# A change to a kernel

A Trainium2 kernel in raw Bass. Each change is traced through the code before it is run; then its result is given, and at the end why.

## The inputs

From the reference program:

~~~python
kernel_name = 'mk_cond_resid_d2_seqx_r2_609f6d'
_drawn_inputs = setup_inputs
def setup_inputs(seed: int=0):
    np.random.seed(seed)
    _w = jnp.asarray
    def _rec_inputs():
        import jax
        import jax.numpy as jnp
        _rk = jax.random.key(seed)
        x = -0.000125 + 0.9999 * jax.random.normal(jax.random.fold_in(_rk, 1), (2, 2048, 512), jnp.float32)
        _lenS = 2048 - jax.random.randint(jax.random.fold_in(_rk, 7), (2,), 0, max(1, 2048 // 4) + 1, jnp.int32)
        _lenS2 = 2048 - jax.random.randint(jax.random.fold_in(_rk, 8), (2,), 0, max(1, 2048 // 4) + 1, jnp.int32)
        cond_1024 = -0.00493535 + 1.00056 * jax.random.normal(jax.random.fold_in(_rk, 11), (2, 512), jnp.float32)
        return (x, cond_1024)
    x, cond_1024 = _rec_inputs()
    def _L0_cond_setup():
        import jax, jax.numpy as jnp
        import numpy as np
        N, T, D, H = (64, 256, 512, 512)
        key = jax.random.key(seed)
        k1, k2, k3, k4 = jax.random.split(key, 4)
        x = jax.random.normal(k1, (N, T, D), dtype=jnp.float32)
        h0 = jax.random.normal(k2, (N, H), dtype=jnp.float32)
        Wx = jax.random.normal(k3, (D, H), dtype=jnp.float32) / np.sqrt(D)
        Wh = jax.random.normal(k4, (H, H), dtype=jnp.float32) / np.sqrt(H)
        b = jnp.zeros((H,), dtype=jnp.float32)
        return {'x': x, 'h0': h0, 'Wx': Wx, 'Wh': Wh, 'b': b}
    _L0_cond_all = _L0_cond_setup()
    _L0_cond_in = {k: v for k, v in _L0_cond_all.items() if k in ('Wx', 'Wh', 'b')}
    del _L0_cond_all
    def _L1_cond_setup():
        import jax, jax.numpy as jnp
        import numpy as np
        N, T, D, H = (64, 256, 512, 512)
        key = jax.random.key(seed)
        k1, k2, k3, k4 = jax.random.split(key, 4)
        x = jax.random.normal(k1, (N, T, D), dtype=jnp.float32)
        h0 = jax.random.normal(k2, (N, H), dtype=jnp.float32)
        Wx = jax.random.normal(k3, (D, H), dtype=jnp.float32) / np.sqrt(D)
        Wh = jax.random.normal(k4, (H, H), dtype=jnp.float32) / np.sqrt(H)
        b = jnp.zeros((H,), dtype=jnp.float32)
        return {'x': x, 'h0': h0, 'Wx': Wx, 'Wh': Wh, 'b': b}
    _L1_cond_all = _L1_cond_setup()
    _L1_cond_in = {k: v for k, v in _L1_cond_all.items() if k in ('Wx', 'Wh', 'b')}
    del _L1_cond_all
    return {'x': x, 'cond_1024': cond_1024, 'L0_cond_Wx': _L0_cond_in['Wx'], 'L0_cond_Wh': _L0_cond_in['Wh'], 'L0_cond_b': _L0_cond_in['b'], 'L1_cond_Wx': _L1_cond_in['Wx'], 'L1_cond_Wh': _L1_cond_in['Wh'], 'L1_cond_b': _L1_cond_in['b']}
def setup_inputs(seed=0):
    import zlib
    import numpy as np
    out = dict(_drawn_inputs(seed))
    spreads = {'L0_cond_b': (0.0, 0.1), 'L1_cond_b': (0.0, 0.1)}
    factors = {'cond_1024': 3.199}
    for name, (base, spread) in spreads.items():
        noise = np.random.default_rng([zlib.crc32(name.encode()), seed]).standard_normal(out[name].shape)
        drawn = base * np.exp(spread * noise) if base else spread * noise
        out[name] = jnp.asarray(drawn.astype(out[name].dtype))
    for name, factor in factors.items():
        out[name] = (out[name] * factor).astype(out[name].dtype)
    return out
~~~

## The kernel

This version passes the check below.

~~~python
import concourse.bass as bass
from concourse import mybir
from contextlib import ExitStack
def residual_rnn_pair(nc, x_t, cond_t, wx0, wh0, b0, wx1, wh1, b1, out_t):
    fp32 = mybir.dt.float32
    fp16 = mybir.dt.float16
    ALU = mybir.AluOpType
    ACT = mybir.ActivationFunctionType
    AX = mybir.AxisListType
    P = 128
    D = wx0.shape[0]
    M = D // P
    B = cond_t.shape[1] // M
    U = 16
    CW = M * U * B
    C = x_t.shape[1] // CW
    S = 2
    HI, LO = 0, 1
    NW = 32
    H = 2
    V = 8
    PARTS = (slice(0, 12), slice(12, U))
    BANK = 512
    GROUP = U * S * B
    MH = M // H
    L = (0, 1)
    WSCALE = 4096.0
    BPARTS = 3
    STORES = [32, 32, 32, 16, 8, 4, 2, 1, 1]
    assert sum(STORES) == C
    B_STEPS = 3 * BPARTS - 1
    W_BLOCKS = [(kind, k) for kind in ("x", "h") for k in range(M)]
    assert len(W_BLOCKS) + BPARTS < U
    wx, wh, bias = (wx0, wx1), (wh0, wh1), (b0, b1)
    with ExitStack() as ctx:
        def sb(name, shape, dt):
            return ctx.enter_context(nc.sbuf_tensor(name, shape, dt))
        def sem(name):
            return ctx.enter_context(nc.semaphore(name))
        def per_layer(make, name, *args):
            return [make(f"{name}{l}", *args) for l in L]
        X = sb("X", [P, C * CW], fp32)
        cond = sb("cond", [P, M * B], fp32)
        w_f32 = {(kind, l): sb(f"w_f32_{kind}{l}", [P, M, D], fp32) for l in L for kind in ("x", "h")}
        w_part = {(kind, l): sb(f"w_part_{kind}{l}", [P, M, S, D], fp16) for l in L for kind in ("x", "h")}
        b_f32 = per_layer(sb, "b_f32_", [P, P], fp32)
        b_rest = per_layer(sb, "b_rest_", [P, P], fp32)
        b_tmp = per_layer(sb, "b_tmp_", [P, P], fp16)
        b_part = per_layer(sb, "b_part_", [P, P], fp16)
        b_select = sb("b_select", [P, M, U, B], fp16)
        x_part = per_layer(sb, "x_part_", [P, M, U, S, B], fp16)
        h_wide = per_layer(sb, "h_wide_", [P, M, NW], fp16)
        h_part = [h[:, :, 0:S * B].rearrange("p m (s b) -> p m s b", s=S) for h in h_wide]
        h_chunk = per_layer(sb, "h_chunk_", [P, M, U, B], fp32)
        z_sum = per_layer(sb, "z_sum_", [P, M, B], fp32)
        banks = ctx.enter_context(nc.psum_tensor("banks", [P, (H + 1) * len(L) * BANK], fp32))
        def z_bank(l, h):
            return (l * (H + 1) + H * h) * BANK
        def xw_bank(l):
            return (l * (H + 1) + 1) * BANK
        def xw_at(l, m):
            return xw_bank(l) + m * GROUP
        def z_terms(l, h, u):
            first, second = sorted((z_bank(l, h), xw_at(l, h * MH) + u * S * B))
            return bass.AP(banks, first, [[(H + 1) * len(L) * BANK, P], [GROUP, MH], [1, B],
                                         [second - first, 2], [B, S]])
        cond_loaded = sem("cond_loaded")
        x_first_loaded = sem("x_first_loaded")
        x_rest_loaded = sem("x_rest_loaded")
        b_loaded = per_layer(sem, "b_loaded_")
        wx_loaded = [[sem(f"wx_loaded_{l}_{h}") for h in range(H)] for l in L]
        wh_loaded = [[sem(f"wh_loaded_{l}_{h}") for h in range(H)] for l in L]
        zeroed = sem("zeroed")
        select_step = sem("select_step")
        wx_hi = per_layer(sem, "wx_hi_")
        wh_hi = per_layer(sem, "wh_hi_")
        wx_ready = per_layer(sem, "wx_ready_")
        wh_ready = per_layer(sem, "wh_ready_")
        b_step = sem("b_step")
        h0_hi = sem("h0_hi")
        x_hi = per_layer(sem, "x_hi_")
        x_ready = sem("x_ready")
        proj_done = per_layer(sem, "proj_done_")
        z_ready = per_layer(sem, "z_ready_")
        sum_ready = per_layer(sem, "sum_ready_")
        tanh_done = per_layer(sem, "tanh_done_")
        h_ready = per_layer(sem, "h_ready_")
        h_used = per_layer(sem, "h_used_")
        pool_waited = sem("pool_waited")
        stored = sem("stored")
        def half(h):
            return slice(h * MH, (h + 1) * MH)
        def halves(c, u, h):
            return c * (H * U) + (H * u + h + 1)
        def x_splits(l, c):
            if isinstance(c, int) and (l, c) == (0, 0):
                return 1
            return 3 * c + (-1, 4)[l]
        def used(c, part):
            return (c + 1) * len(PARTS) + part + 1
        block = ctx.enter_context(nc.Block())
        FIRST = 2 * CW
        @block.sync
        def _(sp):
            def load_weights(kind, l, w, loaded):
                for h in range(H):
                    sp.dma_start(w_f32[kind, l][:, half(h), :],
                                 w[l].rearrange("(k p) n -> p k n", p=P)[:, half(h), :]).then_inc(loaded[l][h], 16)
            def load_bias(l):
                for part in range(BPARTS):
                    sp.dma_start(b_f32[l][32 * part:32 * part + M, :],
                                 bias[l].rearrange("(m p) -> m p", p=P)).then_inc(b_loaded[l], 16)
            load_weights("x", 0, wx, wx_loaded)
            sp.dma_start(X[:, 0:FIRST], x_t[:, 0:FIRST]).then_inc(x_first_loaded, 16)
            sp.wait_ge(zeroed, 1)
            load_bias(0)
            sp.dma_start(cond[:, :], cond_t).then_inc(cond_loaded, 16)
            load_weights("h", 0, wh, wh_loaded)
            load_bias(1)
            load_weights("x", 1, wx, wx_loaded)
            load_weights("h", 1, wh, wh_loaded)
            sp.dma_start(X[:, FIRST:], x_t[:, FIRST:]).then_inc(x_rest_loaded, 16)
            c = 0
            for n in STORES:
                sp.wait_ge(h_used[1], used(c + n - 1, len(PARTS) - 1))
                sp.dma_start(out_t[:, c * CW:(c + n) * CW], X[:, c * CW:(c + n) * CW]).then_inc(stored, 16)
                c += n
            sp.wait_ge(stored, 16 * len(STORES))
        @block.gpsimd
        def _(pool):
            nc.gpsimd.memset(b_select[:, :, :, :], 0.0).then_inc(select_step, 1)
            for part in range(BPARTS):
                pool.wait_ge(select_step, part + 1)
                nc.gpsimd.affine_select(out=b_select[:, :, :, :], in_=b_select[:, :, :, :], compare_op=ALU.not_equal,
                                        fill=WSCALE, base=-32 * part, pattern=[[-1, M], [0, U], [0, B]],
                                        channel_multiplier=1).then_inc(select_step, 1)
            def chunk(c):
                return X[:, bass.ds(c * CW, CW)].rearrange("p (m u b) -> p m u b", m=M, u=U)
            def wait_apart(what, value):
                pool.wait_ge(what, value)
                pool.sem_inc(pool_waited, 1)
            def split_x0(c):
                nc.gpsimd.tensor_copy(x_part[0][:, :, :, HI, :], chunk(c)).then_inc(x_hi[0], 1)
                wait_apart(x_hi[0], c + 1)
                nc.gpsimd.tensor_tensor(x_part[0][:, :, :, LO, :], chunk(c), x_part[0][:, :, :, HI, :],
                                        ALU.subtract).then_inc(x_ready, 1)
            def add_states(l, c, part):
                now = PARTS[part]
                nc.gpsimd.tensor_tensor(chunk(c)[:, :, now, :], chunk(c)[:, :, now, :], h_chunk[l][:, :, now, :],
                                        ALU.add).then_inc(h_used[l], 1)
            def split_x1(c, part):
                now = PARTS[part]
                wait_apart(tanh_done[0], c * (H * U) + H * now.stop)
                nc.gpsimd.tensor_tensor(x_part[1][:, :, now, HI, :], chunk(c)[:, :, now, :], h_chunk[0][:, :, now, :],
                                        ALU.add).then_inc(x_hi[1], 1)
                add_states(0, c, part)
                wait_apart(h_used[0], used(c, part))
                wait_apart(x_hi[1], c * len(PARTS) + part + 1)
                nc.gpsimd.tensor_tensor(x_part[1][:, :, now, LO, :], chunk(c)[:, :, now, :], x_part[1][:, :, now, HI, :],
                                        ALU.subtract).then_inc(x_ready, 1)
            def turn(c, split0=True, layer0=True, layer1=True):
                if split0:
                    wait_apart(proj_done[0], c + 1)
                    split_x0(c + 1)
                if layer0:
                    if not isinstance(c, int) or c >= 1:
                        wait_apart(proj_done[1], c)
                    for part in range(len(PARTS)):
                        split_x1(c, part)
                if layer1:
                    for part, now in enumerate(PARTS):
                        wait_apart(tanh_done[1], (c - 1) * (H * U) + H * now.stop)
                        add_states(1, c - 1, part)
            for l in L:
                pool.sem_inc(h_used[l], len(PARTS))
            pool.wait_ge(x_first_loaded, 16)
            split_x0(0)
            pool.wait_ge(cond_loaded, 16)
            pool.wait_ge(zeroed, 1)
            start = cond[:, :].rearrange("p (m b) -> p m b", m=M)
            for l in L:
                nc.gpsimd.tensor_copy(h_part[l][:, :, HI, :], start).then_inc(h0_hi, 1)
            for l in L:
                pool.wait_ge(h0_hi, l + 1)
                for h in range(H):
                    nc.gpsimd.tensor_tensor(h_part[l][:, half(h), LO, :], start[:, half(h), :],
                                            h_part[l][:, half(h), HI, :], ALU.subtract).then_inc(h_ready[l], 1)
            turn(0, layer1=False)
            pool.wait_ge(x_rest_loaded, 16)
            with pool.Fori(1, C - 1) as c:
                turn(c)
            turn(C - 1, split0=False)
            turn(C, split0=False, layer0=False)
        @block.scalar
        def _(act):
            def convert_weights(l, kind, k):
                loaded, done = (wx_loaded, wx_hi) if kind == "x" else (wh_loaded, wh_hi)
                if k % MH == 0:
                    act.wait_ge(loaded[l][k // MH], 16)
                nc.scalar.activation(w_part[kind, l][:, k, HI, :], w_f32[kind, l][:, k, :], ACT.Copy,
                                     scale=WSCALE).then_inc(done[l], 1)
            for kind, k in W_BLOCKS:
                convert_weights(0, kind, k)
            def step(l, c, u):
                for part, now in enumerate(PARTS):
                    if u == now.start:
                        act.wait_ge(h_used[l], used(c - 1, part))
                for h in range(H):
                    act.wait_ge(sum_ready[l], halves(c, u, h))
                    nc.scalar.activation(h_part[l][:, half(h), HI, :], z_sum[l][:, half(h), :], ACT.Tanh,
                                         scale=1.0 / WSCALE)
                    nc.scalar.activation(h_chunk[l][:, half(h), u, :], z_sum[l][:, half(h), :], ACT.Tanh,
                                         scale=1.0 / WSCALE).then_inc(tanh_done[l], 1)
            for u in range(U):
                step(0, 0, u)
                if u < len(W_BLOCKS):
                    convert_weights(1, *W_BLOCKS[u])
            with act.Fori(1, C) as c:
                for u in range(U):
                    step(0, c, u)
                    step(1, c - 1, u)
            for u in range(U):
                step(1, C - 1, u)
        @block.vector
        def _(dve):
            for l in L:
                nc.vector.memset(b_f32[l][:, :], 0.0)
                nc.vector.memset(b_part[l][:, :], 0.0)
                last = nc.vector.memset(h_wide[l][:, :, :], 0.0)
            last.then_inc(zeroed, 1)
            def split_bias(l, part):
                step = l * B_STEPS + 3 * part
                if part == 0:
                    dve.wait_ge(b_loaded[l], 16 * BPARTS)
                rest = b_rest[l] if part else b_f32[l]
                if part:
                    dve.wait_ge(b_step, step)
                nc.vector.tensor_copy(b_tmp[l][:, :], rest[:, :]).then_inc(b_step, 1)
                dve.wait_ge(b_step, step + 1)
                rows = slice(32 * part, 32 * part + M)
                nc.vector.tensor_copy(b_part[l][rows, :], b_tmp[l][rows, :]).then_inc(b_step, 1)
                if part < BPARTS - 1:
                    nc.vector.tensor_tensor(b_rest[l][:, :], rest[:, :], b_tmp[l][:, :],
                                            ALU.subtract).then_inc(b_step, 1)
            def split_weights(l, kind, k):
                hi, done = (wx_hi, wx_ready) if kind == "x" else (wh_hi, wh_ready)
                dve.wait_ge(hi[l], k + 1)
                nc.vector.scalar_tensor_tensor(
                    out=w_part[kind, l][:, k, LO, :], in0=w_f32[kind, l][:, k, :], scalar=WSCALE,
                    in1=w_part[kind, l][:, k, HI, :], op0=ALU.mult, op1=ALU.subtract).then_inc(done[l], 1)
            for kind, k in W_BLOCKS[:M]:
                split_weights(0, kind, k)
            for part in range(BPARTS):
                split_bias(0, part)
            for kind, k in W_BLOCKS[M:]:
                split_weights(0, kind, k)
            def split_layer1(u):
                if 1 <= u <= len(W_BLOCKS):
                    split_weights(1, *W_BLOCKS[u - 1])
                if 0 < u - len(W_BLOCKS) <= BPARTS:
                    split_bias(1, u - len(W_BLOCKS) - 1)
            registers = [[dve.alloc_register(f"due_{n}_{h}") for h in range(H)] for n in range(2)]
            def counts(n, c, u):
                values = [halves(c, u, h) for h in range(H)]
                if isinstance(c, int):
                    return values
                for register, value in zip(registers[n % 2], values):
                    dve.reg_mov(register, value)
                return [dve.snap(register) for register in registers[n % 2]]
            def steps(order, behind=None):
                order = list(order)
                due = counts(0, *order[0][1:])
                for n, (l, c, u) in enumerate(order):
                    now = due
                    for h in range(H):
                        dve.wait_ge(z_ready[l], now[h])
                        nc.vector.tensor_reduce(z_sum[l][:, half(h), :], z_terms(l, h, u), AX.XY,
                                                ALU.add).then_inc(sum_ready[l], 1)
                    if n + 1 < len(order):
                        due = counts(n + 1, *order[n + 1][1:])
                    for h in range(H):
                        dve.wait_ge(tanh_done[l], now[h])
                        nc.vector.tensor_tensor(h_part[l][:, half(h), LO, :], h_chunk[l][:, half(h), u, :],
                                                h_part[l][:, half(h), HI, :],
                                                ALU.subtract).then_inc(h_ready[l], 1)
                    if behind:
                        behind(u)
            steps(((0, 0, u) for u in range(U)), behind=split_layer1)
            with dve.Fori(1, C) as c:
                steps((l, c - l, u) for u in range(U) for l in L)
            steps((1, C - 1, u) for u in range(U))
        @block.tensor
        def _(pe):
            def project(l):
                into = banks[:, xw_bank(l):xw_bank(l) + M * GROUP]
                last = nc.tensor.matmul(into.rearrange("p (m u s b) -> p m u s b", m=M, u=U, s=S)[:, :, :, HI, :],
                                        b_part[l][:, :], b_select[:, :, :, :],
                                        start=True, stop=False, skip_group_check=True)
                for m in range(M):
                    for k in range(M):
                        for w in range(S):
                            last = nc.tensor.matmul(
                                banks[:, xw_at(l, m):xw_at(l, m) + GROUP],
                                w_part["x", l][:, k, w, m * P:(m + 1) * P],
                                x_part[l][:, k, :, :, :].rearrange("p u s b -> p (u s b)"),
                                start=False, stop=(m, k, w) == (M - 1, M - 1, S - 1), skip_group_check=True)
                last.then_inc(proj_done[l], 1)
            def step(l, t):
                for hk in range(H):
                    for h in range(H):
                        if hk == 0:
                            pe.wait_ge(h_ready[l], t * H + h + 1)
                        for m in range(MH):
                            at = z_bank(l, h) + m * GROUP
                            for k in range(hk * MH, (hk + 1) * MH):
                                for w in range(S):
                                    last = nc.tensor.matmul(
                                        banks[:, at:at + NW],
                                        w_part["h", l][:, k, w, (h * MH + m) * P:(h * MH + m + 1) * P],
                                        h_wide[l][:, k, :], start=(hk, m, k, w) == (0, 0, 0, 0),
                                        stop=(hk, m, k, w) == (H - 1, MH - 1, M - 1, S - 1), skip_group_check=True)
                        if hk == H - 1:
                            last.then_inc(z_ready[l], 1)
            pe.wait_ge(select_step, 1 + BPARTS)
            pe.wait_ge(b_step, B_STEPS)
            pe.wait_ge(wx_ready[0], M)
            pe.wait_ge(x_ready, x_splits(0, 0))
            project(0)
            pe.wait_ge(wh_ready[0], M)
            for t in range(U):
                step(0, t)
            pe.wait_ge(b_step, 2 * B_STEPS)
            pe.wait_ge(wx_ready[1], M)
            pe.wait_ge(wh_ready[1], M)
            with nc.Fori(1, C, engines=(mybir.EngineType.PE,)) as c:
                pe.wait_ge(x_ready, x_splits(0, c))
                pe.wait_ge(sum_ready[0], c * (U * H))
                project(0)
                pe.wait_ge(x_ready, x_splits(1, c - 1))
                pe.wait_ge(sum_ready[1], (c - 1) * (U * H))
                project(1)
                with nc.Fori(0, U, V, engines=(mybir.EngineType.PE,)) as u:
                    for v in range(V):
                        step(0, c * U + u + v)
                        step(1, (c - 1) * U + u + v)
            pe.wait_ge(x_ready, x_splits(1, C - 1) - 1)
            pe.wait_ge(sum_ready[1], (C - 1) * (U * H))
            project(1)
            for u in range(U):
                step(1, (C - 1) * U + u)
def kernel(x, cond_1024, L0_cond_Wx, L0_cond_Wh, L0_cond_b, L1_cond_Wx, L1_cond_Wh, L1_cond_b):
    import numpy as np
    import concourse.bacc as bacc
    from concourse.bass_utils import run_bass_kernel_spmd
    P, U = 128, 16
    x, cond = np.asarray(x), np.asarray(cond_1024)
    B, T, D = x.shape
    M, C = D // P, T // U
    x_t = x.reshape(B, C, U, M, P).transpose(4, 1, 3, 2, 0).reshape(P, -1)
    cond_t = cond.reshape(B, M, P).transpose(2, 1, 0).reshape(P, -1)
    arrays = {"x_t": x_t, "cond_t": cond_t, "wx0": L0_cond_Wx, "wh0": L0_cond_Wh, "b0": L0_cond_b,
              "wx1": L1_cond_Wx, "wh1": L1_cond_Wh, "b1": L1_cond_b}
    arrays = {name: np.ascontiguousarray(a) for name, a in arrays.items()}
    nc = bacc.Bacc("TRN2", target_bir_lowering=False, num_devices=1)
    ins = [nc.dram_tensor(name, a.shape, mybir.dt.from_np(a.dtype), kind="ExternalInput").ap()
           for name, a in arrays.items()]
    out_t = nc.dram_tensor("out_t", x_t.shape, mybir.dt.float32, kind="ExternalOutput").ap()
    residual_rnn_pair(nc, *ins, out_t)
    r = run_bass_kernel_spmd(nc, [arrays], core_ids=[0])
    got = r.results[0]["out_t"]
    return np.ascontiguousarray(got.reshape(P, C, M, U, B).transpose(4, 1, 3, 2, 0).reshape(B, T, D))
~~~

## The check

Each version is built for the chip and then run in the instruction-level simulator with its race detector on. The run must end, and the outputs must be finite and agree with the reference within bounds. A version can fail by a data race, a semaphore race, a deadlock, NaN or inf, wrong values, a read of memory that it has not written, or a refusal by the build. The simulator fills memory that was never written with NaN and refuses most reads of bytes that still belong to an earlier tile.

## Change 1, to the kernel above

~~~diff
--- before.py
+++ after.py
@@ -11,7 +11,9 @@
     D = wx0.shape[0]
     M = D // P
     B = cond_t.shape[1] // M
-    U = 16
+    BU = 16
+    BW = M * BU * B
+    U = 32
     CW = M * U * B
     C = x_t.shape[1] // CW
     S = 2
@@ -19,14 +21,14 @@
     NW = 32
     H = 2
     V = 8
-    PARTS = (slice(0, 12), slice(12, U))
+    PARTS = tuple(slice(u, u + 4) for u in range(0, U, 4))
     BANK = 512
     GROUP = U * S * B
     MH = M // H
     L = (0, 1)
     WSCALE = 4096.0
     BPARTS = 3
-    STORES = [32, 32, 32, 16, 8, 4, 2, 1, 1]
+    STORES = [16, 16, 16, 8, 4, 2, 1, 1]
     assert sum(STORES) == C
     B_STEPS = 3 * BPARTS - 1
     W_BLOCKS = [(kind, k) for kind in ("x", "h") for k in range(M)]
@@ -93,13 +95,14 @@
         def halves(c, u, h):
             return c * (H * U) + (H * u + h + 1)
         def x_splits(l, c):
+            per = U // BU
             if isinstance(c, int) and (l, c) == (0, 0):
-                return 1
-            return 3 * c + (-1, 4)[l]
+                return per
+            return (per + len(PARTS)) * c + (per - len(PARTS), 2 * per + len(PARTS))[l]
         def used(c, part):
             return (c + 1) * len(PARTS) + part + 1
         block = ctx.enter_context(nc.Block())
-        FIRST = 2 * CW
+        FIRST = CW
         @block.sync
         def _(sp):
             def load_weights(kind, l, w, loaded):
@@ -134,29 +137,34 @@
                 nc.gpsimd.affine_select(out=b_select[:, :, :, :], in_=b_select[:, :, :, :], compare_op=ALU.not_equal,
                                         fill=WSCALE, base=-32 * part, pattern=[[-1, M], [0, U], [0, B]],
                                         channel_multiplier=1).then_inc(select_step, 1)
-            def chunk(c):
-                return X[:, bass.ds(c * CW, CW)].rearrange("p (m u b) -> p m u b", m=M, u=U)
+            def x_steps(c, u, n):
+                block = X[:, bass.ds(c * CW + u // BU * BW, BW)].rearrange("p (m u b) -> p m u b", m=M, u=BU)
+                return block[:, :, u % BU:u % BU + n, :]
             def wait_apart(what, value):
                 pool.wait_ge(what, value)
                 pool.sem_inc(pool_waited, 1)
             def split_x0(c):
-                nc.gpsimd.tensor_copy(x_part[0][:, :, :, HI, :], chunk(c)).then_inc(x_hi[0], 1)
-                wait_apart(x_hi[0], c + 1)
-                nc.gpsimd.tensor_tensor(x_part[0][:, :, :, LO, :], chunk(c), x_part[0][:, :, :, HI, :],
-                                        ALU.subtract).then_inc(x_ready, 1)
+                for u in range(0, U, BU):
+                    block = slice(u, u + BU)
+                    nc.gpsimd.tensor_copy(x_part[0][:, :, block, HI, :], x_steps(c, u, BU)).then_inc(x_hi[0], 1)
+                for u in range(0, U, BU):
+                    block = slice(u, u + BU)
+                    wait_apart(x_hi[0], c * (U // BU) + u // BU + 1)
+                    nc.gpsimd.tensor_tensor(x_part[0][:, :, block, LO, :], x_steps(c, u, BU),
+                                            x_part[0][:, :, block, HI, :], ALU.subtract).then_inc(x_ready, 1)
             def add_states(l, c, part):
                 now = PARTS[part]
-                nc.gpsimd.tensor_tensor(chunk(c)[:, :, now, :], chunk(c)[:, :, now, :], h_chunk[l][:, :, now, :],
-                                        ALU.add).then_inc(h_used[l], 1)
+                x = x_steps(c, now.start, now.stop - now.start)
+                nc.gpsimd.tensor_tensor(x, x, h_chunk[l][:, :, now, :], ALU.add).then_inc(h_used[l], 1)
             def split_x1(c, part):
                 now = PARTS[part]
                 wait_apart(tanh_done[0], c * (H * U) + H * now.stop)
-                nc.gpsimd.tensor_tensor(x_part[1][:, :, now, HI, :], chunk(c)[:, :, now, :], h_chunk[0][:, :, now, :],
+                nc.gpsimd.tensor_tensor(x_part[1][:, :, now, HI, :], x_steps(c, now.start, now.stop - now.start), h_chunk[0][:, :, now, :],
                                         ALU.add).then_inc(x_hi[1], 1)
                 add_states(0, c, part)
                 wait_apart(h_used[0], used(c, part))
                 wait_apart(x_hi[1], c * len(PARTS) + part + 1)
-                nc.gpsimd.tensor_tensor(x_part[1][:, :, now, LO, :], chunk(c)[:, :, now, :], x_part[1][:, :, now, HI, :],
+                nc.gpsimd.tensor_tensor(x_part[1][:, :, now, LO, :], x_steps(c, now.start, now.stop - now.start), x_part[1][:, :, now, HI, :],
                                         ALU.subtract).then_inc(x_ready, 1)
             def turn(c, split0=True, layer0=True, layer1=True):
                 if split0:
@@ -343,7 +351,7 @@
                     for v in range(V):
                         step(0, c * U + u + v)
                         step(1, (c - 1) * U + u + v)
-            pe.wait_ge(x_ready, x_splits(1, C - 1) - 1)
+            pe.wait_ge(x_ready, x_splits(1, C - 1) - U // BU)
             pe.wait_ge(sum_ready[1], (C - 1) * (U * H))
             project(1)
             for u in range(U):
~~~

### Trace

1. Hunks in order.
   - Constants: `BU = 16`, `BW = M * BU * B`, `U = 32`. These move `CW`, `C`, `GROUP`, `x_part`, `h_chunk`, `b_select` and the PSUM layout.
   - `PARTS` becomes eight slices of four steps, which touches the counts of `h_used`, `x_hi[1]` and `x_ready`. `STORES` is shortened.
   - `x_splits` is rewritten for `x_ready`.
   - `FIRST` goes from `2 * CW` to `CW`, which moves the boundary between the two loads of `X`.
   - `chunk` becomes `x_steps`; `split_x0` works in two blocks; `add_states` and `split_x1` use `x_steps`.
   - PE's last `x_ready` wait subtracts `U // BU`.

2. Shapes. `D` = 512, `M` = 4, `B` = 2, so `CW` = 4·32·2 = 256, `BW` = 128, and `X` has 2048·4·2 = 16384 columns, giving `C` = 64. `STORES` sums to 48+8+4+2+1+1 = 64, so the assert holds. `len(W_BLOCKS) + BPARTS` = 11 < 32. SBUF growth is about a kilobyte or two per partition in `x_part`, `h_chunk` and `b_select`, beside 64 KiB for `X` and 64 KiB for the weights, so space is not in doubt.

3. PSUM. `GROUP` = 32·2·2 = 128, so `M * GROUP` = 512 fp32, exactly one 2 KiB bank. Does any matmul cross a bank? `xw_at(l, 3)` is 384 into the bank and writes 128 columns, ending at 512. The bias matmul streams 4·32·2 = 256 columns, inside the Trainium skill's PSUM limit of 512 per matmul. The z groups end at 128 + 32 = 160. In `z_terms` the last `xw` offset is 384 + 31·4 + 4 = 512. All stay inside.

4. Layout of `X`. The host still packs blocks of 16 steps (its own `U = 128, 16` assignment). Does `x_steps` match that? A chunk is two such blocks of 128 columns; `c * CW + u // BU * BW` selects one, and the view has `u=BU`. Parts start at 0, 4, ..., 28 with length 4, so none straddles step 16. The last access is 63·256 + 128 + 128 = 16384, the end of the tensor. The inner names called `block` are locals and leave the outer `nc.Block()` alone.

5. `x_ready` counts, with `per` = 2 and eight parts. `split_x0(0)` gives 2, matching the special case. In `turn(0)`, `split_x0(1)` brings 4 and `split_x1(0)` brings 12. The formulas give 10·1 − 6 = 4 and 10·0 + 12 = 12. `turn(1)` reaches 14 and 22; the formulas give 10·2 − 6 = 14 and 10·1 + 12 = 22. At the end there is no `split_x0(64)`: the total is 10·63 + 12 − 2 = 640, which is what the last PE wait asks for.

6. `x_hi[0]`: two copies are issued, then waits for 2c+1 and 2c+2. Both increments come from the one Pool queue, and the first wait guards only the first block's HI data. Each LO subtraction reads its own block. The numbers fit.

7. `h_used`: the seed is 8 and `used(-1, 7)` = 8. ACT waits at u = 0, 4, ..., 28 for `used(c - 1, part)`. Pool increments once per part, so after chunk c the value is 8(c+2), which is `used(c, 7)`. The stores wait on that. Does the finer split build a cycle? ACT's chunk c needs Pool's work of chunk c−1 on layer 0 and of c−2 on layer 1 (its layer-1 step being chunk c−1), both in `turn(c - 1)`, which needs only projections and tanh results of earlier trips. No cycle appears.

8. `FIRST`. Which chunks does the first load bring? `sp.dma_start(X[:, 0:FIRST], x_t[:, 0:FIRST])` now writes columns 0 to 255, chunk 0 alone. The remainder, 256 to 16383, comes from `sp.dma_start(X[:, FIRST:], x_t[:, FIRST:]).then_inc(x_rest_loaded, 16)`, issued last among the loads.

9. Who reads column 256 first? Pool runs `pool.wait_ge(x_first_loaded, 16)`, `split_x0(0)`, the state set-up, then `turn(0, layer1=False)`, and only afterwards `pool.wait_ge(x_rest_loaded, 16)`. In `turn(0)`, `split0` is True: `wait_apart(proj_done[0], c + 1)` waits for 1, then `split_x0(c + 1)` is `split_x0(1)`. Its copies read `x_steps(1, 0, 16)` = columns 256 to 383 and `x_steps(1, 16, 16)` = 384 to 511. Those belong to the second load.

10. Could another wait order that load before the read? `proj_done[0]` = 1 follows PE's waits on `select_step`, `b_step`, `wx_ready[0]` and `x_ready` at 2. These trace to `wx_loaded[0]`, `b_loaded[0]` and `x_first_loaded`. None includes `x_rest_loaded`, whose only wait is the Pool line after `turn(0)`. SP's place in line gives nothing: the Trainium skill says two DMAs through the same engine are not ordered, and that the completion semaphore is the ordering available. Before the change `FIRST` was 2·128 = 256 with 128-column chunks, so chunk 1 was inside the first load.

11. How does it look when run? SP has no wait after `zeroed` before issuing the big load, so the write of about 8 MB is probably in flight while Pool reads, behind three megabyte-sized weight loads and more. The bytes may still be NaN, and they would pass into `x_part[0]`. On every schedule the DMA write and the Pool read are unordered, whatever the bytes hold.

12. Remaining places. `split_x1(0)` touches chunk 0 alone. From `turn(1)` on, Pool has passed the `x_rest_loaded` wait. PE's inner loop `Fori(0, U, V)` runs four trips of eight, and `sum_ready` counts scale with `U * H` = 64.

13. Weighing. The recounted semaphores, PSUM offsets and blocked layout hold. The shortened first load leaves Pool's read of chunk 1 without a wait on the DMA that writes it. The unordered pair is certain on every schedule; NaN or unwritten bytes depend on timing and come as its consequence. The forecast is a data race on `X[:, 256:512]`, with a read of unwritten memory as the nearest alternative.

Verdict before the run: it fails with a data race (chance of passing: 3 in 100).

### Result

The version read memory that it had not written, or went out of bounds.

~~~text
RuntimeError: Attempt to read data for sbuf tensor X (id: 6) accessed memory that's uninitialized
~~~

## Trying a fix

Steps 8 and 9 found it: the uninitialized part of `sbuf tensor X (id: 6)` is likely columns 256 to 511, since the message names none. `FIRST = CW` set it off. The first load must cover chunks 0 and 1, as `turn(0)` needs both before `x_rest_loaded`.

~~~diff
--- before.py
+++ after.py
@@ -103,5 +103,5 @@
             return (c + 1) * len(PARTS) + part + 1
         block = ctx.enter_context(nc.Block())
-        FIRST = CW
+        FIRST = 2 * CW
         @block.sync
         def _(sp):
~~~

With 512 columns in the first load, both blocks of `split_x0(1)` read bytes covered by Pool's wait on `x_first_loaded`; chunk 2 is first read in `turn(1)`, after the wait on `x_rest_loaded`. The two loads stay disjoint, and no count or allocation moves. The remaining risk is a second fault hidden behind this early stop, but the recounted `x_ready` total of 640, `h_used` and the PSUM bounds agree, so a pass is expected. Chance of passing: 90 in 100.

The patched version passed the check.

The run confirms that the new `FIRST` lets the check pass; the patched version was not run on a chip. It cures the fault: Pool's wait on `x_first_loaded` now covers chunk 1. It gives up the shorter first load, so `split_x0(0)` waits for 512 columns. "must cover" is too strong: by the code, `pool.wait_ge(x_rest_loaded, 16)` placed before `turn(0, layer1=False)` would also order the read.

## Why change 1 failed

The deciding rule, in the Trainium skill's DMA page, is that a DMA's data can be relied on as landed only once its semaphore has received the full increment; a wait on an earlier load's semaphore does not vouch for a later load's columns. Before the change, `FIRST = 2 * CW` kept both chunks that `turn(0)` uses behind `x_first_loaded`. The fault is real for a chip too: Pool could take stale bytes as chunk 1 there (not run).

The trace in hindsight. Steps 8 to 10 reached the real cause; step 13 ranked the symptom wrongly. It called the unordered pair "certain on every schedule", forecast a race report and put unwritten memory second, assuming without checking that the unordered pair would be reported first. Step 11 already held the contrary evidence: the load "probably in flight", about 8 MB behind three weight loads, and bytes that "may still be NaN". Its next words, that they would pass into `x_part[0]`, did not come true: the message reports that the read of `X` was itself refused.

The printed order in `block.sync` shows the rest load last among the loads, while of the loads Pool's read waits only for the first one of `X`, `cond`, and the layer-0 `wx` and bias. When bytes have never been written, the check on the read itself can stop the run, and the stated check lists that outcome separately.

Step 1 says that the boundary between the loads moves, and step 13 that the first load is shortened. Counted in columns neither is true: `FIRST` is 256 before and after the change. The chunk doubled from 128 to 256 columns, so the same load now holds one chunk instead of two. The `x_ready` counts of step 5 recount correctly, and the patched version passed with them unchanged.

To carry over. When a chunk size or the boundary of a split load changes, recompute which columns each load's semaphore covers and check every read that is not ordered after a wait on the load that writes its columns. If the late load is the first write of those bytes and has probably not landed by that read, an unwritten-memory report can come in place of a race report, as it did here.
